# A change to a kernel

A Trainium2 kernel in raw Bass. Each change is traced through the code before it is run; then its result is given, and at the end why.

## The inputs

From the reference program:

~~~python
kernel_name = 'mk_decoder_preln_d2_seqx_r8_4a52e8'
~~~

The reference program's inputs, by name, type and shape:

~~~text
x: float32 [8, 256, 128]
ctx_1024: float32 [8, 256, 128]
L0_attn_ln_w: float32 [128]
L0_attn_ln_b: float32 [128]
L0_attn_W_in: float32 [128, 512]
L0_attn_conv_w: float32 [256, 1, 4]
L0_attn_conv_b: float32 [256]
L0_attn_W_xproj: float32 [256, 136]
L0_attn_W_dt: float32 [8, 256]
L0_attn_b_dt: float32 [256]
L0_attn_A_log: float32 [256, 64]
L0_attn_D: float32 [256]
L0_attn_W_out: float32 [256, 128]
L0_xattn_Wq: float32 [128, 1024]
L0_xattn_Wk: float32 [128, 1024]
L0_xattn_Wv: float32 [128, 1024]
L0_xattn_Wk_ip: float32 [128, 1024]
L0_xattn_Wv_ip: float32 [128, 1024]
L0_xattn_Wk_ap: float32 [128, 1024]
L0_xattn_Wv_ap: float32 [128, 1024]
L0_xattn_Wo: float32 [1024, 128]
L0_xattn_bo: float32 [128]
L0_xattn_rel_k: float32 [33, 64]
L0_xattn_rel_v: float32 [33, 64]
L0_xattn_alpha: float32 []
L0_xattn_beta: float32 []
L0_ffn_shared_up: float32 [512, 128]
L0_ffn_shared_gate: float32 [512, 128]
L0_ffn_shared_down: float32 [128, 512]
L0_ffn_routed_up: float32 [7, 512, 128]
L0_ffn_routed_gate: float32 [7, 512, 128]
L0_ffn_routed_down: float32 [7, 128, 512]
L0_ffn_router_w: float32 [7, 128]
L1_attn_Wq: float32 [128, 128]
L1_attn_bq: float32 [128]
L1_attn_Wk: float32 [128, 128]
L1_attn_bk: float32 [128]
L1_attn_Wv: float32 [128, 128]
L1_attn_bv: float32 [128]
L1_attn_temperature: float32 [16, 1, 1]
L1_xattn_wq: float32 [128, 128]
L1_xattn_wk: float32 [128, 128]
L1_xattn_wv: float32 [128, 128]
L1_xattn_wo: float32 [128, 128]
L1_ffn_w_fc: float32 [512, 128]
L1_ffn_b_fc: float32 [512]
L1_ffn_w_proj: float32 [128, 512]
L1_ffn_b_proj: float32 [128]
~~~

## The kernel

This version passes the check below. Parts that the changes do not touch are left out, as marked.

~~~python
import numpy as np
from contextlib import ExitStack
import concourse.bass as bass
import concourse.mybir as mybir
F32 = mybir.dt.float32
BF16 = mybir.dt.bfloat16
ALU = mybir.AluOpType
ACT = mybir.ActivationFunctionType
AX_X = mybir.AxisListType.X
P = 128
B, L, D = 8, 256, 128
TILES = B * 2
TOK = B * L
BANK = 512
EPS = 1e-5
class Chain:
    def __init__(self, engine, sem):
        self.engine, self.sem, self.count = engine, sem, 0
# ... lines 19 to 24 left out
    def sem(name):
        taken.append(nc.alloc_semaphore(name=prefix + name))
        return taken[-1]
# ... lines 28 to 34 left out
class Norm:
    def __init__(self, sb, sem, squares):
        self.neg_mean, self.var, self.rs = (sb(n, [P, TILES]) for n in ("neg_mean", "var", "rs"))
        self.mhalf, self.squares = sb("mhalf", [P, TILES]), squares
        self.sum_done, self.mean_ready, self.squared, self.rs_step, self.rs_ready, self.xn_ready = (sem(n) for n in (
            "sum_done", "mean_ready", "squared", "rs_step", "rs_ready", "xn_ready"))
def norm_means(nc, dve, norm, x):
    for q in range(4):
        r = slice(4 * q, 4 * q + 4)
        nc.vector.tensor_reduce(norm.neg_mean[:, r], x[:, r, :], AX_X, ALU.add).then_inc(norm.sum_done, 1)
        dve.wait_ge(norm.sum_done, q + 1)
        nc.vector.tensor_scalar(norm.neg_mean[:, r], norm.neg_mean[:, r], -1.0 / D, None, ALU.mult)\
            .then_inc(norm.mean_ready, 1)
def norm_squares(nc, act, norm, x):
    for t in range(TILES):
        if t % 4 == 0:
            act.wait_ge(norm.mean_ready, t // 4 + 1)
        ins = nc.scalar.activation(norm.squares[:, t, :], x[:, t, :], ACT.Square, bias=norm.neg_mean[:, t:t + 1],
                                   accum_out=norm.var[:, t:t + 1])
        if t % 4 == 3:
            ins.then_inc(norm.squared, 1)
def norm_rsqrt_quarter(nc, pool, norm, q):
    r = slice(4 * q, 4 * q + 4)
    nc.gpsimd.tensor_scalar(norm.rs[:, r], norm.var[:, r], 1.0 / D, EPS, ALU.mult, ALU.add).then_inc(norm.rs_step, 1)
    pool.wait_ge(norm.rs_step, q + 2)
    nc.gpsimd.tensor_tensor(norm.rs[:, r], norm.rs[:, r], norm.mhalf[:, r], ALU.pow).then_inc(norm.rs_ready, 1)
def norm_rsqrt(nc, pool, norm):
    nc.gpsimd.memset(norm.mhalf[:], -0.5).then_inc(norm.rs_step, 1)
    for q in range(4):
        pool.wait_ge(norm.squared, q + 1)
        norm_rsqrt_quarter(nc, pool, norm, q)
def norm_apply(nc, dve, norm, x, xn):
    for t in range(TILES):
        if t % 4 == 0:
            dve.wait_ge(norm.mean_ready, t // 4 + 1)
            dve.wait_ge(norm.rs_ready, t // 4 + 1)
        ins = nc.vector.tensor_scalar(xn[:, t, :], x[:, t, :], norm.neg_mean[:, t:t + 1], norm.rs[:, t:t + 1],
                                      ALU.add, ALU.mult)
        if t % 4 == 3:
            ins.then_inc(norm.xn_ready, 1)
def after(engine, sem, count):
    if not isinstance(count, int) or count > 0:
        engine.wait_ge(sem, count)
def mamba_stage(nc, io, x_res):
# ... lines 79 to 89 left out
    with ExitStack() as ctx:
        def sb(name, shape, dt=F32):
            return ctx.enter_context(nc.sbuf_tensor("m_" + name, shape, dt))
        sem = stage_semaphores(nc, ctx, "m_")
        ident = sb("ident", [P, P])
# ... lines 95 to 118 left out
        banks = ctx.enter_context(nc.psum_tensor("m_banks", [P, 8, BANK], F32))
        pairs = [banks[:, 2 * i:2 * i + 2, :].rearrange("p a n -> p (a n)") for i in range(4)]
        xn = work[2][:, 0:TOK].rearrange("p (n d) -> p n d", d=D)
        squares = work[3][:, 0:TOK].rearrange("p (n d) -> p n d", d=D)
        xn_t = work[3][:, 0:TOK]
        norm = Norm(sb, sem, squares)
# ... lines 125 to 137 left out
        loaded = sem("loaded")
# ... lines 139 to 156 left out
        block = ctx.enter_context(nc.Block())
        LOADS = [(ident, "ident"), (w_in, "m_w_in"), (ln_wb, "m_ln"), (cols_in, "m_cols"), (w_bc, "m_w_bc"),
# ... lines 159 to 171 left out
        def _(sp):
            for dst, src in LOADS:
                sp.dma_start(dst[:], io[src]).then_inc(loaded, 16)
            for h in range(2):
                cols = slice(h * HALF, (h + 1) * HALF)
                sp.wait_ge(low_copied, h + 1)
                sp.dma_start(b_dram[:, cols], low[RANK:, cols]).then_inc(b_stored[h], 16)
            def fetch(quarter, j, n, slot):
                after(sp, bx_ready, n - (B_DEEP - 1))
                sp.dma_start(b_rows[:, slot, :],
                             b_dram[bass.ds(j, 1), quarter * QUARTER:(quarter + 1) * QUARTER]
                             .to_broadcast([P, QUARTER])).then_inc(b_loaded[slot], 16)
            for quarter in range(QUARTERS):
                if quarter % 2 == 0:
                    sp.wait_ge(b_stored[quarter // 2], 16)
                steps(nc.sync, fetch, quarter, B_DEEP, B_DEEP)
        @block.gpsimd
        def _(pool):
            chain = Chain(pool, pool_step)
            nc.gpsimd.memset(norm.mhalf[:], -0.5).then_inc(norm.rs_step, 1)
            pool.wait_ge(norm.rs_step, 1)
            for q in range(4):
                r = slice(4 * q, 4 * q + 4)
                pool.wait_ge(norm.squared, q + 1)
                nc.gpsimd.tensor_scalar(rs2[:, r], norm.var[:, r], (1.0 + EPS) / D, EPS * EPS, ALU.mult, ALU.add)\
                    .then_inc(rs2_step, 1)
                pool.wait_ge(rs2_step, q + 1)
                nc.gpsimd.tensor_tensor(rs2[:, r], rs2[:, r], norm.mhalf[:, r], ALU.pow).then_inc(rs2_ready, 1)
            chain.link(nc.gpsimd.tensor_scalar(norm.rs[:], norm.var[:], 1.0 / D, EPS, ALU.mult, ALU.add))
            chain.link(nc.gpsimd.tensor_tensor(norm.rs[:], norm.rs[:], norm.mhalf[:], ALU.pow))
            nc.gpsimd.tensor_scalar(keep[:], norm.rs[:], 1.0, 1.0, ALU.mult, ALU.add).then_inc(kept_step, 1)
            nc.gpsimd.tensor_tensor(shift[:], norm.rs[:], norm.neg_mean[:], ALU.mult).then_inc(kept_step, 1)
            pool.wait_ge(scan_setup, 1)
            def weigh(quarter, j, n, slot):
                cols = slice(quarter * QUARTER, (quarter + 1) * QUARTER)
                after(pool, scanned, n - 1)
                pool.wait_ge(b_loaded[slot], (n - slot) * (16 // B_DEEP) + 16)
                nc.gpsimd.tensor_tensor(bx[slot % 2].rearrange("p (k n) -> p k n", k=CT), du[:, :, cols],
                                        over_k(b_rows[:, slot, :]), ALU.mult).then_inc(bx_ready, 1)
            for quarter in range(QUARTERS):
                steps(nc.gpsimd, weigh, quarter, B_DEEP, B_DEEP)
        @block.scalar
        def _(act):
            norm_squares(nc, act, norm, x_res[:])
            act.wait_ge(loaded, 16 * len(LOADS))
            act.wait_ge(pad_zeroed, 2)
            act.wait_ge(norm.squared, 4)
            def turned_copy(q):
                act.wait_ge(turned, q + 1)
                nc.scalar.activation(
                    xn_t[:, q * BANK:(q + 1) * BANK].rearrange("p (b r h) -> p b h r", b=2, h=2),
                    banks[:, q, :].rearrange("p (b h r) -> p b h r", b=2, h=2), ACT.Identity,
                    scale=ln_wb[:, 0:1], bias=ln_wb[:, 1:2]).then_inc(xnt_ready[1], 1)
# ... lines 225 to 318 left out
        def _(dve):
# ... lines 320 to 325 left out
            dve.wait_ge(loaded, 16 * len(LOADS))
            for q in range(4):
# ... lines 328 to 331 left out
                ins.then_inc(norm.xn_ready, 1)
# ... lines 333 to 438 left out
        def _(pe):
            pe.wait_ge(loaded, 16 * len(LOADS))
            def turn(half):
                for t in range(8 * half, 8 * half + 8):
                    if t % 4 == 0:
                        pe.wait_ge(norm.xn_ready, t // 4 + 1)
# ... lines 445 to 564 left out
def cross_attention_stage(nc, io, x_res):
    H, DH, MAXREL = 16, 64, 16
# ... lines 567 to 571 left out
    PAIRS = H // 2
# ... lines 573 to 576 left out
    DEEP = 4
    LAG = 3
    Q_DEEP = 8
    with ExitStack() as ctx:
        def sb(name, shape, dt=F32):
            return ctx.enter_context(nc.sbuf_tensor("c_" + name, shape, dt))
        sem = stage_semaphores(nc, ctx, "c_")
        ident = sb("ident", [P, P])
        weights = sb("weights", [P, 7, INNER])
        band = weights[0:TEXT].rearrange("p a n -> p (a n)")[:, 0:NEAR * DH].rearrange("p (i d) -> p i d", d=DH)
        w_q, w_k, w_v = weights[:, 0, :], weights[:, 1:4, :], weights[:, 4:7, :]
        w_o = sb("w_o", [P, PAIRS, D])
# ... lines 589 to 600 left out
        ctx_t = sb("ctx_t", [P, L])
        k_ip = sb("k_ip", [P, PAIRS, B * IMG])
        v_ip_dram = nc.dram_tensor("c_v_ip_scratch", (B * IMG, INNER), F32, kind="Internal").ap()
        v_ap_dram = nc.dram_tensor("c_v_ap_scratch", (B * FAR, INNER), F32, kind="Internal").ap()
# ... lines 605 to 624 left out
        banks = ctx.enter_context(nc.psum_tensor("c_banks", [P, 8, BANK], F32))
# ... lines 626 to 630 left out
        loaded, kv_loaded = sem("loaded"), sem("kv_loaded")
# ... lines 632 to 646 left out
        y_done, y_added = sem("y_done"), sem("y_added")
# ... lines 648 to 652 left out
        block = ctx.enter_context(nc.Block())
        xn = q_b[:].rearrange("p a n -> p (a n)").rearrange("p (n d) -> p n d", d=D)
        norm = Norm(sb, sem, k_b[:].rearrange("p a n -> p (a n)").rearrange("p (n d) -> p n d", d=D))
        LOADS = [(ident, "ident"), (w_o, "c_wo"), (bias_o, "c_bo"), (rel_k, "c_rel_k"),
# ... lines 657 to 671 left out
        def _(sp):
            sp.dma_start(w_q, io["c_weights"][:, 0, :]).then_inc(loaded, 16)
            for dst, src in LOADS:
                sp.dma_start(dst[:], io[src]).then_inc(loaded, 16)
            sp.dma_start(far_in, io["c_ctx"][:, 0::2, :]).then_inc(far_loaded, 16)
            sp.dma_start(weights[:, 1:7, :], io["c_weights"][:, 1:7, :]).then_inc(kv_loaded, 16)
            def load(b, slot, last=False):
                for c in range(2):
                    after(sp, pj_done[c], (b - 1) * UNITS + 1)
                sp.dma_start(ctx_in[:], io["c_ctx"][:, bass.ds(2 * b, 2), :]).then_inc(ctx_loaded, 16)
                if isinstance(b, int) and b == 0:
                    for i, (r0, r1) in enumerate(FAR_ROWS):
                        sp.wait_ge(far_kept, i + 2)
                        dst = v_ip_dram if r0 is None else v_ap_dram[r0:r1, :]
                        sp.dma_start(dst, far_v[i][0:r1 - (r0 or 0), :]).then_inc(far_stored, 16)
# ... lines 687 to 696 left out
        def _(pool):
            norm_rsqrt(nc, pool, norm)
            pool.wait_ge(norm.xn_ready, 4)
            pool.wait_ge(loaded, 16 * (len(LOADS) + 1))
# ... lines 701 to 739 left out
        def _(act):
# ... lines 741 to 746 left out
            act.wait_ge(loaded, 16 * (len(LOADS) + 1))
# ... lines 748 to 757 left out
            for pair in range(PAIRS):
                if pair in FAR_AT:
                    keep_far(FAR_AT[pair])
                act.wait_ge(near_q, 2 * pair + 1)
# ... lines 762 to 766 left out
            def copy_projected(b, slot, step):
# ... lines 768 to 774 left out
                elif step <= 4:
                    k = pj[0].rearrange("p (a n) -> p a n", a=2)
                    nc.scalar.activation(k_of[slot][:, 4 * i:4 * i + 2, 0:TEXT], k[:, :, 0:TEXT], ACT.Identity,
                                         bias=rel_k0[:])
# ... lines 779 to 792 left out
            def body(b, slot, last=False):
                for n in range(H + LAG + 1):
                    if n < H:
                        act.wait_ge(max_done, b * H + (n + 1))
                        after(act, turned, b * H + (n + 1 - DEEP))
                        for a in range(2):
                            for seg, (k0, k1) in enumerate(SEG):
                                ins = nc.scalar.activation(e_b[:, n % DEEP, a, k0:k1], s_bank[n % 2][:, a, k0:k1], ACT.Exp,
                                                           bias=nmax[:, n % DEEP, a, seg:seg + 1],
                                                           accum_out=z_sum[:, n % DEEP, a, seg:seg + 1])
# ... lines 803 to 805 left out
                    if n >= LAG + 2 and (n - LAG) % 2 == 0:
                        pair = (n - LAG - 2) // 2
                        if pair == 0:
                            after(act, y_done, b)
                        act.wait_ge(out_done, b * H + (2 * pair + 2))
# ... lines 811 to 825 left out
        def _(dve):
            norm_means(nc, dve, norm, x_res[:])
            norm_apply(nc, dve, norm, x_res[:], xn)
            dve.wait_ge(loaded, 16 * (len(LOADS) + 1))
# ... lines 830 to 843 left out
            for pair in range(PAIRS):
                dve.wait_ge(near_q, 2 * pair + 2)
# ... lines 846 to 883 left out
            def add_y(b):
                dve.wait_ge(y_done, b + 1)
                x_b = x_res[:, bass.ds(2 * b, 2), :]
                nc.vector.tensor_tensor(x_b, x_b, y_bank.rearrange("p (a n) -> p a n", a=2), ALU.add)\
                    .then_inc(y_added, 1)
# ... lines 889 to 938 left out
        def _(pe):
            pe.wait_ge(loaded, 16 * (len(LOADS) + 1))
# ... lines 941 to 944 left out
            for t in range(TILES):
                if t % 4 == 0:
                    pe.wait_ge(norm.xn_ready, t // 4 + 1)
# ... lines 948 to 952 left out
            def project_far(step):
# ... lines 954 to 960 left out
                else:
                    r0, r1 = FAR_ROWS[step - 1]
                    src = far_ip if r0 is None else far_ap[:, r0:r1]
# ... lines 964 to 976 left out
            def project(b, step):
# ... lines 978 to 984 left out
                for c in range(2):
# ... lines 986 to 990 left out
                    elif step <= 2:
                        for a in range(2):
                            pair = 4 * i + 2 * c + a
                            ins = nc.tensor.matmul(pj[c][:, a * L:(a + 1) * L], w_q[:, pair * P:(pair + 1) * P],
                                                   xb[:, bass.ds(b, 1), :], start=True, stop=True)
                    elif step <= 4:
                        for a in range(2):
                            pair = 4 * i + 2 * c + a
# ... lines 999 to 1036 left out
            def body(b, slot, last=False):
# ... lines 1038 to 1042 left out
                for n in range(H + LAG + 1):
# ... lines 1044 to 1065 left out
                    if n > LAG:
                        m = n - LAG - 1
                        pe.wait_ge(t_copied, b * H + (m + 1))
                        pair = m // 2
# ... lines 1070 to 1095 left out
            pe.wait_ge(y_added, B)
# ... lines 1097 to 1111 left out
def turn_tiles(nc, pe, src, ident, dst, done, ready=None):
    for t in range(TILES):
        if ready and t % 4 == 0:
            pe.wait_ge(ready, t // 4 + 1)
        ins = nc.tensor.transpose(dst[:, t // 4, (t % 4) * P:(t % 4 + 1) * P], src[:, t, :], ident)
        if t % 4 == 3:
            ins.then_inc(done, 1)
def experts_stage(nc, io, x_res):
# ... lines 1120 to 1125 left out
    ROW = D + 1
    RING, W_RING, Y_RING = 3, 4, 6
    PAD_ROUND = 1.5 * 2.0 ** 23 * GROUP
    with ExitStack() as ctx:
        def sb(name, shape, dt=F32):
            return ctx.enter_context(nc.sbuf_tensor("e_" + name, shape, dt))
        sem = stage_semaphores(nc, ctx, "e_")
        x_sorted = nc.dram_tensor("e_x_sorted", (SLOTS, ROW), F32, kind="Internal").ap()
        y_pairs = nc.dram_tensor("e_y_pairs", (2 * TOK + SLOTS, D), F32, kind="Internal").ap()
        ident, below, ones = (sb(n, [P, P]) for n in ("ident", "below", "ones"))
# ... lines 1136 to 1141 left out
        xn = [sb(f"xn{j}", [P, TILES, ROW]) for j in range(2)]
        norm = Norm(sb, sem, sb("squares", [P, TILES, D]))
# ... lines 1144 to 1152 left out
        before, owner = sb("before", [P, GROUPS, E - 1]), sb("owner", [P, GROUPS])
# ... lines 1154 to 1162 left out
        banks = ctx.enter_context(nc.psum_tensor("e_banks", [P, 8, BANK], F32))
        loaded, dve_step, filled = sem("loaded"), sem("dve_step"), sem("filled")
# ... lines 1165 to 1169 left out
        gu_done, silu_done, h_done, down_done, y_added = (sem(n) for n in (
# ... lines 1171 to 1178 left out
        block = ctx.enter_context(nc.Block())
        LOADS = [(ident, "ident"), (rank, "e_rank"), (w_router, "e_router"), (below, "e_below"), (first, "e_first"),
                 (starts, "e_starts"), (ids, "e_ids"), (lane, "e_lane")]
        @block.sync
        def _(sp):
            for dst, src in LOADS:
                sp.dma_start(dst[:], io[src]).then_inc(loaded, 16)
            for i, name in enumerate(("e_gate", "e_up", "e_down")):
                sp.dma_start(w_shared[:, i, :], io[name][0]).then_inc(shared_loaded, 16)
            sp.dma_start(x_sorted.rearrange("(p n) r -> p (n r)", p=P), io["e_fill"]).then_inc(filled, 16)
            sp.wait_ge(scattered, 2 * TILES * 16)
            for i in range(GROUPS):
                after(sp, row_ready, i - RING + 1)
                sp.dma_start(rows[:, i % RING, :, :],
                             x_sorted[i * GROUP:(i + 1) * GROUP, :].rearrange("(h p) r -> p h r", p=P))\
                    .then_inc(row_loaded[i % RING], 16)
            for i in range(Y_RING):
                sp.wait_ge(y_stored[i], 32 * len(range(i, GROUPS, Y_RING)))
            for q in range(4):
                for j in range(2):
                    start = j * TOK + q * BANK
                    sp.dma_start(y_back[:, j, 4 * q:4 * q + 4, :],
                                 y_pairs[start:start + BANK, :].rearrange("(t p) d -> p t d", p=P))\
                        .then_inc(y_loaded[q], 16)
        @block.gpsimd
        def _(pool):
# ... lines 1205 to 1207 left out
            pool.wait_ge(norm.xn_ready, 4)
# ... lines 1209 to 1215 left out
            for t in range(TILES):
                for j in range(2):
                    nc.gpsimd.indirect_dma_start(
                        x_sorted[:, :], bass.IndirectOffsetOnAxis(ap=place_i[j][:, t:t + 1], axis=0),
                        xn[j][:, t, :], None).then_inc(scattered, 16)
# ... lines 1221 to 1234 left out
        def _(act):
# ... lines 1236 to 1239 left out
            act.wait_ge(loaded, 16 * len(LOADS))
            act.wait_ge(norm.xn_ready, 4)
            for j in range(2):
                nc.scalar.activation(xn[j][:, :, D], ids[:, j, :], ACT.Copy).then_inc(xn_copied, 1)
            nc.scalar.activation(xn[1][:, :, 0:D], xn[0][:, :, 0:D], ACT.Copy).then_inc(xn_copied, 1)
# ... lines 1245 to 1271 left out
        def _(dve):
# ... lines 1273 to 1277 left out
            dve.wait_ge(loaded, 16 * len(LOADS))
# ... lines 1279 to 1316 left out
            def find_owners():
                chain.link(nc.vector.tensor_tensor(before[:], starts[:],
                                                   ends[:, 1:E].unsqueeze(1).to_broadcast([P, GROUPS, E - 1]), ALU.is_ge))
                chain.link(nc.vector.tensor_reduce(owner[:], before[:], AX_X, ALU.add))
                chain.link(nc.vector.tensor_scalar(owner[:], owner[:], E - 2.0, float(P), ALU.min, ALU.mult))
                nc.vector.tensor_scalar(w_row[:], owner[:], lane[:, 0:1], None, ALU.add).then_inc(owners_ready, 1)
            def add_shared(c):
                dve.wait_ge(down_done, c + 1)
                nc.vector.tensor_tensor(x_res[:, 4 * c:4 * c + 4, :],
                                        banks[:, 4 + c % 2, :].rearrange("p (t d) -> p t d", d=D),
                                        x_res[:, 4 * c:4 * c + 4, :], ALU.add).then_inc(y_added, 1)
# ... lines 1328 to 1357 left out
            chain.link(nc.vector.tensor_reduce(total[:], expo[:], AX_X, ALU.add))
            chain.link(nc.vector.reciprocal(total[:], total[:]))
            chain.link(nc.vector.tensor_tensor(expo[:], expo[:], bcast(total[:], E), ALU.mult))
            for j in range(2):
                chain.link(nc.vector.tensor_tensor(hit[:], expo[:], best[j][:], ALU.mult))
                chain.link(nc.vector.tensor_reduce(share[:, j, :], hit[:], AX_X, ALU.add))
# ... lines 1364 to 1369 left out
            for q in range(4):
                r = slice(4 * q, 4 * q + 4)
# ... lines 1372 to 1379 left out
        @block.tensor
        def _(pe):
            pe.wait_ge(loaded, 16 * len(LOADS))
            def turn(q):
                pe.wait_ge(norm.xn_ready, q + 1)
                for t in range(4):
                    ins = nc.tensor.transpose(banks[:, q, t * P:(t + 1) * P], xn[0][:, 4 * q + t, 0:D], ident[:])
# ... lines 1387 to 1409 left out
            def down(c):
                pe.wait_ge(h_done, c * FT + FT)
                after(pe, y_added, c - 1)
# ... lines 1413 to 1434 left out
            def turn_rows(i):
                pe.wait_ge(row_loaded[i % RING], 16 * (i // RING + 1))
                after(pe, row_ready, i - 1)
                for h in range(2):
                    ins = nc.tensor.transpose(banks[:, 4 + i % 2, h * P:(h + 1) * P], rows[:, i % RING, h, 0:D], ident[:])
# ... lines 1440 to 1462 left out
            pe.wait_ge(y_added, CH)
# ... lines 1464 to 1472 left out
def channel_attention_stage(nc, io, x_res, context):
    H, DH = 16, 8
    PIECES = 3
    STACK = PIECES * PIECES * DH
    DEEP, LAG = 6, 5
    with ExitStack() as ctx:
        def sb(name, shape, dt=F32):
# ... lines 1480 to 1486 stand in the diff
        temp = sb("temp", [P, 1])
        xn = sb("xn", [P, TILES, D])
        norm = Norm(sb, sem, sb("squares", [P, TILES, D]))
        xn_t = sb("xn_t", [P, TOK])
# ... lines 1491 to 1493 left out
        pieces = sb("pieces", [P, B, 2 * PIECES, L], BF16)
        k_stack, v_stack = (sb(n, [STACK, 2, H, L], BF16) for n in ("k_stack", "v_stack"))
# ... lines 1496 to 1503 stand in the diff
        y_bank = [banks[:, DEEP + i, 0:L] for i in range(2)]
        def xn_t_heads(q):
# ... lines 1506 to 1508 left out
        loaded, q_zeroed = sem("loaded"), sem("q_zeroed")
        turned, xnt_ready = sem("turned"), [sem("xnt_ready0"), sem("xnt_ready1")]
# ... lines 1511 to 1516 stand in the diff
        stacked = [[sem(f"stacked{i}_{g}") for g in range(2)] for i in range(2)]
        scored, max_done, exp_done, z_done, q_scaled, out_done, y_added = (sem(n) for n in (
            "scored", "max_done", "exp_done", "z_done", "q_scaled", "out_done", "y_added"))
        block = ctx.enter_context(nc.Block())
        LOADS = [(ident, "ident"), (w_q, "h_wq"), (w_kv, "h_wkv"), (b_q, "h_bq"), (b_kv, "h_bkv"), (temp, "h_temp")]
        HEADS = B * H
        @block.sync
# ... lines 1524 to 1530 stand in the diff
                sp.wait_ge(split_done, b + 1)
                sp.dma_start(piece_dram[b].rearrange("i p n -> p i n"), pieces[:, b, :, :]).then_inc(stored[b], 16)
                sp.wait_ge(stored[b], 16)
                after(sp, scored, (b - 1) * H)
                rows = piece_dram[b].rearrange("i (d g h) n -> g (i d) (h n)", g=2, h=H // 2)
                for g in range(2):
                    heads = slice(g * (H // 2), (g + 1) * (H // 2))
                    for i in range(PIECES):
                        sp.dma_start(v_stack[i * PIECES * DH:(i + 1) * PIECES * DH, slot, heads, :]
                                     .rearrange("p h n -> p (h n)"),
                                     rows[g, PIECES * DH:2 * PIECES * DH, :]).then_inc(stacked[slot][g], 16)
                        for j in range(PIECES):
                            at = (i * PIECES + j) * DH
                            sp.dma_start(k_stack[at:at + DH, slot, heads, :].rearrange("p h n -> p (h n)"),
                                         rows[g, i * DH:(i + 1) * DH, :]).then_inc(stacked[slot][g], 16)
        @block.gpsimd
        def _(pool):
            chain = Chain(pool, pool_step)
            norm_rsqrt(nc, pool, norm)
            def split(b, step):
# ... lines 1551 to 1556 left out
                elif step == 2:
                    chain.link(nc.gpsimd.tensor_copy(part[:, :, 1, :], rest[:]))
                else:
# ... lines 1560 to 1565 stand in the diff
                if b == 0:
                    nc.gpsimd.memset(q_heads[:], 0.0).then_inc(q_zeroed, 1)
                    pool.wait_ge(q_zeroed, 1)
            pool.wait_ge(q_ready, 4)
            for n in range(HEADS):
                b, m = n // H, n % H
                pool.wait_ge(z_done, n + 1)
                after(pool, out_done, n + 1 - H)
                nc.gpsimd.tensor_tensor(q_heads[:, :, m, m * DH:(m + 1) * DH], q_t[:, 2 * b:2 * b + 2, m::H],
# ... lines 1575 to 1580 stand in the diff
            act.wait_ge(loaded, 16 * len(LOADS))
            for q in (1, 3):
                act.wait_ge(turned, q + 1)
                nc.scalar.activation(xn_t_heads(q), turned_heads(q), ACT.Copy).then_inc(xnt_ready[1], 1)
            for q in range(4):
                act.wait_ge(q_done, q + 1)
                nc.scalar.activation(q_t[:, 4 * q:4 * q + 4, :], banks[:, 4 + q, :].rearrange("p (a r) -> p a r", a=4),
                                     ACT.Identity, bias=b_q[:]).then_inc(q_ready, 1)
            for q in range(4):
                act.wait_ge(a_turned, q + 1)
                nc.scalar.activation(a_ctx_t[:, q * BANK:(q + 1) * BANK], banks[:, q, :], ACT.Copy).then_inc(a_ctx_ready, 1)
            for g in range(4):
                act.wait_ge(a_tok_done, g + 1)
                nc.scalar.activation(a_k_tok[:].rearrange("p h (b d) -> p b h d", d=D)[:, 2 * g:2 * g + 2, :, :],
                                     banks[:, 4 + g, :].rearrange("p (b h d) -> p b h d", b=2, h=2), ACT.Copy)\
                    .then_inc(a_tok_ready, 1)
            for n in range(4):
# ... lines 1598 to 1603 stand in the diff
                after(act, z_done, n + 1 - DEEP)
                for a in range(2):
# ... lines 1606 to 1611 stand in the diff
            norm_apply(nc, dve, norm, x_res[:], xn[:])
            dve.wait_ge(loaded, 16 * len(LOADS))
            for q in (0, 2):
# ... lines 1615 to 1625 left out
                                               op0=ALU.mult, op1=ALU.add).then_inc(kv_ready, 1)
            def add_y(b):
                dve.wait_ge(out_done, b * H + H)
# ... lines 1629 to 1634 stand in the diff
                nc.vector.reciprocal(z_inv[:, n % DEEP, :], z_sum[:, n % DEEP, :]).then_inc(z_done, 1)
            for n in range(HEADS):
                dve.wait_ge(scored, n + 1)
                after(dve, exp_done, n + 1 - DEEP)
                nc.vector.tensor_reduce(nmax[:, n % DEEP, :], s_bank[n % DEEP], AX_X, ALU.max, negate=True)\
                    .then_inc(max_done, 1)
                if n >= 3:
# ... lines 1642 to 1650 stand in the diff
            turn_tiles(nc, pe, xn, ident[:], banks, turned, norm.xn_ready)
            def project_kv(b):
                after(pe, kv_ready, 2 * (b - 3))
# ... lines 1654 to 1663 left out
            for q in range(4):
                nc.tensor.matmul(banks[:, 4 + q, :], w_q[:], xn_t[:, q * BANK:(q + 1) * BANK], start=True, stop=True)\
                    .then_inc(q_done, 1)
            for b in range(1, B):
# ... lines 1668 to 1674 stand in the diff
                for i in range(4):
                    t = 4 * g + i
                    ins = nc.tensor.matmul(banks[:, 4 + g, i * D:(i + 1) * D], a_ctx_t[:, t * P:(t + 1) * P], a_w_k[:],
# ... lines 1678 to 1680 left out
            for n in range(4):
                for half in range(2):
                    ins = nc.tensor.matmul(banks[:, n, :], a_dft[:, half, n // 2, :],
# ... lines 1684 to 1687 left out
            def read_out(n):
                b, m = n // H, n % H
                pe.wait_ge(q_scaled, n + 1)
                if m == 0:
                    after(pe, y_added, b - 1)
# ... lines 1693 to 1696 left out
            for n in range(HEADS):
# ... lines 1698 to 1705 left out
                if n >= LAG:
                    read_out(n - LAG)
            for n in range(HEADS - LAG, HEADS):
                read_out(n)
def correlation_stage(nc, io, x_res, context):
    H, DH = 16, 8
    LAGS, KEPT = L, int(np.floor(np.log(L)))
    C = B * D
    with ExitStack() as ctx:
# ... lines 1715 to 1730 stand in the diff
        q_tok, q_f = sb("q_tok", [P, 2, C]), sb("q_f", [P, 2, C])
        prod = sb("prod", [P, 3, C])
# ... lines 1733 to 1743 left out
        banks = ctx.enter_context(nc.psum_tensor("a_banks", [P, 8, BANK], F32))
        loaded, cross_ready, dve_step = (sem(n) for n in ("loaded", "cross_ready", "dve_step"))
        x_turned, xt_ready, tok_done, tok_ready = (sem(n) for n in ("x_turned", "xt_ready", "tok_done", "tok_ready"))
# ... lines 1747 to 1749 left out
            "prod_ready", "corr_done", "corr_copied", "top_done"))
        max_done = sem("max_done")
# ... lines 1752 to 1769 stand in the diff
                    .then_inc(f_ready[1], 1)
            for q in range(4):
                act.wait_ge(v_done, q + 1)
                nc.scalar.activation(v_tok[:, 4 * q:4 * q + 4, :], banks[:, 6 + q % 2, :].rearrange("p (a d) -> p a d", a=4),
                                     ACT.Copy).then_inc(v_ready, 1)
            for b in range(B):
                act.wait_ge(corr_done, b + 1)
                after(act, top_done, b - 3)
                nc.scalar.activation(corr[:, b % 4, :], banks[:, b % 4, 0:LAGS], ACT.Copy).then_inc(corr_copied, 1)
            for q in range(4):
                act.wait_ge(vo_done, q + 1)
                nc.scalar.activation(v_out[:, 4 * q:4 * q + 4, :], banks[:, 6 + q % 2, :].rearrange("p (a d) -> p a d", a=4),
                                     ACT.Copy).then_inc(vo_ready, 1)
            act.wait_ge(soft_in, 1)
            nc.scalar.activation(soft[:], soft[:], ACT.Exp).then_inc(soft_done, 1)
            act.wait_ge(mix_turned, 2)
            nc.scalar.activation(mix_t[:, 4:8, :], banks[:, 5, :].rearrange("p (b d) -> p b d", b=4), ACT.Copy)\
                .then_inc(mt_ready, 1)
# ... lines 1788 to 1795 stand in the diff
            for g in range(4):
                dve.wait_ge(tok_done, g + 1)
# ... lines 1798 to 1804 left out
            nc.vector.tensor_tensor(prod[:, 0, :], q_f[:, 0, :], k_f[:, 0, :], ALU.mult).then_inc(prod_ready, 1)
            nc.vector.tensor_tensor(cross[:], q_f[:, 0, :], k_f[:, 1, :], ALU.mult).then_inc(cross_ready, 1)
            dve.wait_ge(f_ready[1], 2)
            chain.link(nc.vector.tensor_tensor(prod[:, 2, :], q_f[:, 1, :], k_f[:, 0, :], ALU.mult))
            nc.vector.tensor_tensor(prod[:, 1, :], q_f[:, 1, :], k_f[:, 1, :], ALU.mult).then_inc(prod_ready, 1)
# ... lines 1810 to 1824 left out
            chain.link(nc.vector.tensor_reduce(total[:], soft[:], AX_X, ALU.add))
            chain.link(nc.vector.reciprocal(total[:], total[:]))
            chain.link(nc.vector.tensor_tensor(soft[:], soft[:], bcast(total[:], KEPT), ALU.mult))
            dve.wait_ge(loaded, 16 * len(LOADS))
# ... lines 1829 to 1833 left out
            chain.link(nc.vector.tensor_reduce(shares[:], spread[:, :, :, 0:KEPT], AX_X, ALU.add))
# ... lines 1835 to 1837 left out
            chain.link(nc.vector.tensor_reduce(rolled[:], spread[:], AX_X, ALU.add))
# ... lines 1839 to 1846 left out
            for q in range(4):
                dve.wait_ge(y_done, q + 1)
                x_q = x_res[:, 4 * q:4 * q + 4, :]
# ... lines 1850 to 1857 stand in the diff
                    ins = nc.tensor.matmul(banks[:, 4 + g, t % 4 * D:(t % 4 + 1) * D], xn_t[:, t * P:(t + 1) * P], w_q[:],
                                           start=True, stop=True)
                ins.then_inc(tok_done, 1)
            pe.wait_ge(tok_ready, 4)
            for n in range(4):
                for half in range(2):
                    ins = nc.tensor.matmul(banks[:, n, :], dft_x[:, half, n // 2, :],
# ... lines 1865 to 1870 stand in the diff
                    ins = nc.tensor.matmul(banks[:, 6 + q % 2, t % 4 * D:(t % 4 + 1) * D], ctx_t[:, t * P:(t + 1) * P], w_v[:],
                                           start=True, stop=True)
# ... lines 1873 to 1875 left out
            for b in range(B):
                after(pe, corr_copied, b - 3)
                for i in range(3):
                    ins = nc.tensor.matmul(banks[:, b % 4, 0:LAGS], prod[:, i, b * D:(b + 1) * D], inverse[:, i, :],
# ... lines 1880 to 1882 left out
            for q in range(4):
                after(pe, vo_ready, q - 1)
                for t in range(4 * q, 4 * q + 4):
                    ins = nc.tensor.matmul(banks[:, 6 + q % 2, t % 4 * D:(t % 4 + 1) * D], v_tok[:, t, :], w_o[:],
# ... lines 1887 to 1889 left out
            for b in range(B):
                ins = nc.tensor.transpose(banks[:, 4 + b // 4, (b % 4) * D:(b % 4 + 1) * D], mix[:, b, :], ident[:])
# ... lines 1892 to 1901 left out
def quantized_ffn_stage(nc, io, x_res):
# ... lines 1903 to 1910 left out
    with ExitStack() as ctx:
        def sb(name, shape, dt=F32):
            return ctx.enter_context(nc.sbuf_tensor("f_" + name, shape, dt))
        sem = stage_semaphores(nc, ctx, "f_")
# ... lines 1915 to 1919 left out
        xn = sb("xn", [P, TILES, D])
        norm = Norm(sb, sem, sb("squares", [P, TILES, D]))
        xn_q = sb("xn_q", [P, TILES, D], BF16)
        xn_t = sb("xn_t", [P, TOK], BF16)
# ... lines 1924 to 1928 left out
        banks = ctx.enter_context(nc.psum_tensor("f_banks", [P, 6, BANK], F32))
        banks_b = ctx.enter_context(nc.psum_tensor("f_banks_b", [P, 2, 2 * BANK], BF16))
        loaded, dve_step = sem("loaded"), sem("dve_step")
        wq_ready, w_turned, w_ready, xq_ready, x_turned, xt_ready = (sem(n) for n in (
            "wq_ready", "w_turned", "w_ready", "xq_ready", "x_turned", "xt_ready"))
        fc_done, fc_ready, gelu_done, amax_ready, shifted, hq_ready, h_turned, ht_ready, y_done, y_added = (
            sem(n) for n in ("fc_done", "fc_ready", "gelu_done", "amax_ready", "shifted", "hq_ready", "h_turned",
                             "ht_ready", "y_done", "y_added"))
        x_biased = sem("x_biased")
        block = ctx.enter_context(nc.Block())
        LOADS = [(w_fc, "f_wfc"), (w_pr, "f_wpr"), (ident_b, "f_ident"), (b_fc, "f_bfc"), (b_pr, "f_bpr")]
        def blocks(ap):
            return ap.rearrange("p (k c) -> p k c", c=BLK)
        @block.sync
        def _(sp):
            for dst, src in LOADS:
                sp.dma_start(dst[:], io[src]).then_inc(loaded, 16)
        @block.gpsimd
        def _(pool):
            norm_rsqrt(nc, pool, norm)
            pool.wait_ge(loaded, 16 * len(LOADS))
            pool.wait_ge(norm.xn_ready, 4)
            nc.gpsimd.tensor_tensor(x_res[:], x_res[:], b_pr[:].unsqueeze(1).to_broadcast([P, TILES, D]), ALU.add)\
                .then_inc(x_biased, 1)
            for t in range(STEPS):
                pool.wait_ge(amax_ready, t + 1)
                h = blocks(act_h[:, t % 3, :])
                nc.gpsimd.tensor_tensor(h, h, bcast(amax_h[:, t % 3, :], BLK), ALU.add).then_inc(shifted, 1)
        @block.scalar
        def _(act):
            norm_squares(nc, act, norm, x_res[:])
            act.wait_ge(w_turned, 1)
            nc.scalar.activation(w_fc_t[:], banks_b[:, 0, 0:FF], ACT.Copy).then_inc(w_ready, 1)
            act.wait_ge(w_turned, 2)
            nc.scalar.activation(w_pr_t[:], banks_b[:, 1, 0:FF].rearrange("p (f n) -> p f n", f=FT), ACT.Copy)\
                .then_inc(w_ready, 1)
            for t in range(STEPS + 3):
                if t < STEPS:
                    act.wait_ge(fc_ready, t + 1)
                    after(act, hq_ready, t - 2)
                    nc.scalar.activation(act_h[:, t % 3, :], fc[:, t % 2, :], ACT.Gelu).then_inc(gelu_done, 1)
                if t > 2:
                    m = t - 3
                    act.wait_ge(h_turned, m + 1)
                    after(act, y_done, m - 1)
                    nc.scalar.activation(h_t[:, m % 2, :], banks_b[:, m % 2, :], ACT.Copy).then_inc(ht_ready, 1)
        @block.vector
        def _(dve):
# ... lines 1977 to 1982 left out
            def quantize(src, dst, amax):
                chain.link(nc.vector.tensor_reduce(amax, src, AX_X, ALU.max, apply_absolute_value=True))
                chain.link(magic(amax))
                chain.link(nc.vector.tensor_tensor(src, src, bcast(amax, BLK), ALU.add))
                return nc.vector.tensor_tensor(dst, src, bcast(amax, BLK), ALU.subtract)
            norm_means(nc, dve, norm, x_res[:])
            dve.wait_ge(loaded, 16 * len(LOADS))
# ... lines 1990 to 1992 left out
            norm_apply(nc, dve, norm, x_res[:], xn[:])
            for q in range(2):
                r = slice(8 * q, 8 * q + 8)
                dve.wait_ge(norm.xn_ready, 2 * q + 2)
                quantize(blocks(xn[:, r, :].rearrange("p t d -> p (t d)")),
                         blocks(xn_q[:, r, :].rearrange("p t d -> p (t d)")),
                         amax_x[:, r, :].rearrange("p t k -> p (t k)")).then_inc(xq_ready, 1)
            for q in range(2):
                dve.wait_ge(x_turned, q + 1)
                nc.vector.tensor_copy(xn_t[:, q * 1024:(q + 1) * 1024], banks_b[:, q, :]).then_inc(xt_ready, 1)
            for t in range(STEPS + 4):
# ... lines 2004 to 2009 left out
                if 1 <= t <= STEPS:
                    m = t - 1
                    dve.wait_ge(gelu_done, m + 1)
                    chain.link(nc.vector.tensor_reduce(amax_h[:, m % 3, :], blocks(act_h[:, m % 3, :]), AX_X, ALU.max,
# ... lines 2014 to 2022 left out
                if t >= 4:
# ... lines 2024 to 2026 left out
                    nc.vector.tensor_tensor(x_res[:, 2 * m:2 * m + 2, :], x_res[:, 2 * m:2 * m + 2, :],
                                            banks[:, 4 + m % 2, 0:2 * D].rearrange("p (a n) -> p a n", a=2), ALU.add)\
                        .then_inc(y_added, 1)
        @block.tensor
        def _(pe):
            pe.wait_ge(loaded, 16 * len(LOADS))
# ... lines 2033 to 2039 left out
            for t in range(TILES):
# ... lines 2041 to 2043 left out
                if t % 8 == 7:
                    ins.then_inc(x_turned, 1)
            pe.wait_ge(xt_ready, 2)
            for t in range(STEPS + 4):
# ... lines 2048 to 2061 left out
                if t >= 4:
                    m = t - 4
                    pe.wait_ge(ht_ready, m + 1)
                    after(pe, y_added, m - 1)
# ... lines 2066 to 2071 left out
def decoder(nc, io, out):
# ... lines 2073 to 2075 left out
    with ExitStack() as ctx:
        x_res = ctx.enter_context(nc.sbuf_tensor("x_res", [P, TILES, D], F32))
        x_rows = x_res[:].rearrange("p (b h) d -> p b (h d)", h=2)
        with ExitStack() as step:
            x_loaded = step.enter_context(nc.semaphore("x_loaded"))
            block = step.enter_context(nc.Block())
            @block.sync
            def _(sp):
                sp.dma_start(x_rows, rows(io["x"])).then_inc(x_loaded, 16)
                sp.wait_ge(x_loaded, 16)
# ... lines 2086 to 2093 stand in the diff
        with ExitStack() as step:
            x_stored = step.enter_context(nc.semaphore("x_stored"))
            block = step.enter_context(nc.Block())
            @block.sync
            def _(sp):
                sp.dma_start(rows(out), x_rows).then_inc(x_stored, 16)
                sp.wait_ge(x_stored, 16)
def lay_out(i):
# ... lines 2102 to 2111 left out
    o["ident"] = np.eye(128, dtype=np.float32)
# ... lines 2113 to 2125 left out
    o["c_ctx"] = a["ctx_1024"].reshape(16, 128, 128).transpose(1, 0, 2)
# ... lines 2127 to 2152 left out
    for n in ("wq", "wk"):
        o["a_" + n] = a["L1_xattn_" + n].reshape(128, 16, 8).transpose(0, 2, 1).reshape(128, 128)
    o["a_wv"], o["a_wo"] = a["L1_xattn_wv"], a["L1_xattn_wo"]
# ... lines 2156 to 2159 left out
    o["a_dft_x"] = parts.reshape(128, 2, 2, 128).astype(np.float32)
    o["a_dft_ctx"] = parts.reshape(2, 128, 2, 128).transpose(1, 0, 2, 3).astype(np.float32)
# ... lines 2162 to 2165 left out
    o["a_inverse"] = np.stack([inv_cos, inv_second, inv_sin], axis=1).astype(np.float32)
# ... lines 2167 to 2177 left out
def kernel(**inputs):
# ... lines 2179 to 2182 left out
    for name, array in lay_out(inputs).items():
        arrays["in_" + name] = np.ascontiguousarray(array)
        io[name] = nc.dram_tensor("in_" + name, array.shape, mybir.dt.from_np(array.dtype), kind="ExternalInput").ap()
# ... lines 2186 to 2191 left out
~~~

## The check

Each version is built for the chip and then run in the instruction-level simulator with its race detector on. The run must end, and the outputs must be finite and agree with the reference within bounds. A version can fail by a data race, a semaphore race, a deadlock, NaN or inf, wrong values, a read of memory that it has not written, or a refusal by the build. The simulator fills memory that was never written with NaN and refuses most reads of bytes that still belong to an earlier tile. The race detector takes semaphore waits and drains, with what follows from them, as order. Queue order serves between TensorE's matmuls and transposes, except in the row-tile case below; on another engine it does not order a compute instruction's write after an earlier compute instruction's read, whatever the distance. It also counts as data races, when nothing orders them, two engines on one PSUM bank and 32-partition quadrant, reads included; two matmuls from different row tiles of one tiling mode into one bank and quadrant; and two Pool instructions in which different Q7 cores both read or both write the same 16 partitions, the cores being counted from each operand's start partition. A wait on an engine's compute instruction covers its earlier compute instructions. Most reads of SBUF or PSUM bytes last written under another tensor's name are refused, padding included.

## Change 1, to the kernel above

~~~diff
--- before.py
+++ after.py
@@ -1480,7 +1480,7 @@
             return ctx.enter_context(nc.sbuf_tensor("h_" + name, shape, dt))
         sem = stage_semaphores(nc, ctx, "h_")
         piece_dram = nc.dram_tensor("h_piece_scratch", (B, 2 * PIECES, P, L), BF16, kind="Internal").ap()
-        ident = sb("ident", [P, P])
+        a_ctx_t, a_k_f, a_xn, ident, a_w_q, a_dft_x = context
         w_q, w_kv = sb("w_q", [P, D]), sb("w_kv", [P, 2 * D])
         b_q, b_kv = sb("b_q", [P, 1]), sb("b_kv", [P, 2 * D])
         b_v_temp = sb("b_v_temp", [P, D])
@@ -1496,8 +1496,9 @@
         q_heads = sb("q_heads", [P, 2, H, P])
         e_b = sb("e_b", [P, DEEP, 2, L])
         nmax, z_sum, z_inv = (sb(n, [P, DEEP, 2]) for n in ("nmax", "z_sum", "z_inv"))
-        a_ctx_t, a_k_f = context
         a_ctx_in, a_k_tok = sb("a_ctx_in", [P, TILES, D]), sb("a_k_tok", [P, 2, B * D])
+        ln_mean, ln_var, ln_rs = (sb(n, [P, TILES]) for n in ("ln_mean", "ln_var", "ln_rs"))
+        ln_squares = sb("ln_squares", [P, 2, D])
         a_w_k, a_dft = sb("a_w_k", [P, D]), sb("a_dft", [P, 2, 2, P])
         banks = ctx.enter_context(nc.psum_tensor("h_banks", [P, 8, BANK], F32))
         s_bank = [banks[:, i, :].rearrange("p (a n) -> p a n", a=2) for i in range(DEEP)]
@@ -1511,6 +1512,8 @@
         q_done, q_ready, kv_done, kv_ready, bias_ready = (sem(n) for n in (
             "q_done", "q_ready", "kv_done", "kv_ready", "bias_ready"))
         pool_step, split_done = sem("pool_step"), sem("split_done")
+        ln_summed, ln_mean_ready, ln_squared, ln_step, ln_rs_ready = (sem(n) for n in (
+            "ln_summed", "ln_mean_ready", "ln_squared", "ln_step", "ln_rs_ready"))
         a_loaded, a_turned, a_ctx_ready, a_tok_done, a_tok_ready, a_f_done, a_f_ready = (sem(n) for n in (
             "a_loaded", "a_turned", "a_ctx_ready", "a_tok_done", "a_tok_ready", "a_f_done", "a_f_ready"))
         stored = [sem(f"stored{b}") for b in range(B)]
@@ -1524,7 +1527,7 @@
         def _(sp):
             for dst, src in LOADS:
                 sp.dma_start(dst[:], io[src]).then_inc(loaded, 16)
-            for dst, src in ((a_ctx_in, "c_ctx"), (a_w_k, "a_wk"), (a_dft, "a_dft_ctx")):
+            for dst, src in ((a_ctx_in, "c_ctx"), (a_w_k, "a_wk"), (a_dft, "a_dft_ctx"), (a_w_q, "a_wq"), (a_dft_x, "a_dft_x")):
                 sp.dma_start(dst[:], io[src]).then_inc(a_loaded, 16)
             for b in range(B):
                 slot = b % 2
@@ -1560,6 +1563,12 @@
                     nc.gpsimd.tensor_tensor(part[:, :, 2, :], rest[:], part[:, :, 1, :], ALU.subtract)\
                         .then_inc(split_done, 1)
                     pool.wait_ge(split_done, b + 1)
+            def invert_deviation(b):
+                r = slice(2 * b, 2 * b + 2)
+                pool.wait_ge(ln_squared, b + 1)
+                nc.gpsimd.tensor_scalar(ln_rs[:, r], ln_var[:, r], 1.0 / D, EPS, ALU.mult, ALU.add).then_inc(ln_step, 1)
+                pool.wait_ge(ln_step, b + 1)
+                nc.gpsimd.tensor_tensor(ln_rs[:, r], ln_rs[:, r], norm.mhalf[:, r], ALU.pow).then_inc(ln_rs_ready, 1)
             for b in range(2):
                 for step in range(4):
                     split(b, step)
@@ -1575,6 +1584,9 @@
                                         bcast(z_inv[:, n % DEEP, :], DH), ALU.mult).then_inc(q_scaled, 1)
                 if m % 4 == 3 and b + 2 < B:
                     split(b + 2, m // 4)
+                if m == 8 and b > 0:
+                    invert_deviation(b - 1)
+            invert_deviation(B - 1)
         @block.scalar
         def _(act):
             norm_squares(nc, act, norm, x_res[:])
@@ -1598,6 +1610,13 @@
                 act.wait_ge(a_f_done, n + 1)
                 nc.scalar.activation(a_k_f[:, n // 2, (n % 2) * BANK:(n % 2 + 1) * BANK], banks[:, n, :], ACT.Copy)\
                     .then_inc(a_f_ready, 1)
+            def deviations(b):
+                act.wait_ge(ln_mean_ready, b + 1)
+                after(act, ln_squared, b)
+                for t in range(2 * b, 2 * b + 2):
+                    ins = nc.scalar.activation(ln_squares[:, t % 2, :], x_res[:, t, :], ACT.Square, bias=ln_mean[:, t:t + 1],
+                                               accum_out=ln_var[:, t:t + 1])
+                ins.then_inc(ln_squared, 1)
             for n in range(HEADS):
                 act.wait_ge(max_done, n + 1)
                 after(act, out_done, n + 1 - DEEP)
@@ -1606,6 +1625,9 @@
                     ins = nc.scalar.activation(e_b[:, n % DEEP, a, :], s_bank[n % DEEP][:, a, :], ACT.Exp,
                                                bias=nmax[:, n % DEEP, a:a + 1], accum_out=z_sum[:, n % DEEP, a:a + 1])
                 ins.then_inc(exp_done, 1)
+                if n % H == 10 and n > H:
+                    deviations(n // H - 1)
+            deviations(B - 1)
         @block.vector
         def _(dve):
             norm_means(nc, dve, norm, x_res[:])
@@ -1629,6 +1651,18 @@
                 x_b = x_res[:, 2 * b:2 * b + 2, :]
                 nc.vector.tensor_tensor(x_b, x_b, y_bank[b % 2].rearrange("p (a n) -> p a n", a=2), ALU.add)\
                     .then_inc(y_added, 1)
+                dve.wait_ge(y_added, b + 1)
+                nc.vector.tensor_reduce(ln_mean[:, 2 * b:2 * b + 2], x_b, AX_X, ALU.add).then_inc(ln_summed, 1)
+            def scale_mean(b):
+                r = slice(2 * b, 2 * b + 2)
+                dve.wait_ge(ln_summed, b + 1)
+                nc.vector.tensor_scalar(ln_mean[:, r], ln_mean[:, r], -1.0 / D, None, ALU.mult).then_inc(ln_mean_ready, 1)
+            def normalize(b):
+                dve.wait_ge(ln_mean_ready, b + 1)
+                dve.wait_ge(ln_rs_ready, b + 1)
+                for t in range(2 * b, 2 * b + 2):
+                    nc.vector.tensor_scalar(a_xn[:, t, :], x_res[:, t, :], ln_mean[:, t:t + 1], ln_rs[:, t:t + 1],
+                                            ALU.add, ALU.mult)
             def invert(n):
                 dve.wait_ge(exp_done, n + 1)
                 after(dve, q_scaled, n + 1 - DEEP)
@@ -1642,9 +1676,15 @@
                     invert(n - 3)
                 if n % H == LAG + 2 and n > H:
                     add_y(n // H - 1)
+                if n % H == LAG + 3 and n > H:
+                    scale_mean(n // H - 1)
+                if n % H == LAG + 9 and n > H:
+                    normalize(n // H - 1)
             for n in range(HEADS - 3, HEADS):
                 invert(n)
             add_y(B - 1)
+            scale_mean(B - 1)
+            normalize(B - 1)
         @block.tensor
         def _(pe):
             pe.wait_ge(loaded, 16 * len(LOADS))
@@ -1668,7 +1708,7 @@
                 project_kv(b)
             pe.wait_ge(kv_ready, 2 * B)
             pe.wait_ge(q_ready, 4)
-            pe.wait_ge(a_loaded, 48)
+            pe.wait_ge(a_loaded, 80)
             turn_tiles(nc, pe, a_ctx_in, ident[:], banks, a_turned)
             for g in range(4):
                 pe.wait_ge(a_ctx_ready, g + 1)
@@ -1715,16 +1755,12 @@
         def sb(name, shape, dt=F32):
             return ctx.enter_context(nc.sbuf_tensor("a_" + name, shape, dt))
         sem = stage_semaphores(nc, ctx, "a_")
-        ident = sb("ident", [P, P])
-        w_q, w_v, w_o = (sb(n, [P, D]) for n in ("w_q", "w_v", "w_o"))
-        dft_x = sb("dft_x", [P, 2, 2, P])
+        w_v, w_o = (sb(n, [P, D]) for n in ("w_v", "w_o"))
         inverse = sb("inverse", [P, 3, LAGS])
         lag_iota = sb("lag_iota", [P, DH])
         roll = sb("roll", [P, DH, DH])
         head_cols = sb("head_cols", [P, H])
-        xn = sb("xn", [P, TILES, D])
-        norm = Norm(sb, sem, sb("squares", [P, TILES, D]))
-        ctx_t, k_f = context
+        ctx_t, k_f, xn, ident, w_q, dft_x = context
         xn_t = sb("xn_t", [P, TOK])
         v_tok = sb("v_tok", [P, TILES, D])
         v_out = sb("v_out", [P, TILES, D])
@@ -1752,18 +1788,14 @@
         soft_in, soft_done, mix_ready, mix_turned, mt_ready, y_done = (sem(n) for n in (
             "soft_in", "soft_done", "mix_ready", "mix_turned", "mt_ready", "y_done"))
         block = ctx.enter_context(nc.Block())
-        LOADS = [(ident, "ident"), (w_q, "a_wq"), (dft_x, "a_dft_x"), (w_v, "a_wv"), (inverse, "a_inverse"),
+        LOADS = [(w_v, "a_wv"), (inverse, "a_inverse"),
                  (w_o, "a_wo"), (lag_iota, "a_iota"), (roll, "a_roll"), (head_cols, "a_heads")]
         @block.sync
         def _(sp):
             for dst, src in LOADS:
                 sp.dma_start(dst[:], io[src]).then_inc(loaded, 16)
-        @block.gpsimd
-        def _(pool):
-            norm_rsqrt(nc, pool, norm)
         @block.scalar
         def _(act):
-            norm_squares(nc, act, norm, x_res[:])
             for n in (2, 3):
                 act.wait_ge(f_done, n + 1)
                 nc.scalar.activation(q_f[:, 1, (n % 2) * BANK:(n % 2 + 1) * BANK], banks[:, n, :], ACT.Copy)\
@@ -1788,8 +1820,6 @@
         @block.vector
         def _(dve):
             chain = Chain(dve, dve_step)
-            norm_means(nc, dve, norm, x_res[:])
-            norm_apply(nc, dve, norm, x_res[:], xn[:])
             for q in range(4):
                 dve.wait_ge(x_turned, q + 1)
                 nc.vector.tensor_copy(xn_t[:, q * BANK:(q + 1) * BANK], banks[:, q, :]).then_inc(xt_ready, 1)
@@ -1850,8 +1880,7 @@
                 chain.link(nc.vector.tensor_tensor(x_q, x_q, banks[:, q, :].rearrange("p (a n) -> p a n", a=4), ALU.add))
         @block.tensor
         def _(pe):
-            pe.wait_ge(loaded, 16 * len(LOADS))
-            turn_tiles(nc, pe, xn, ident[:], banks, x_turned, norm.xn_ready)
+            turn_tiles(nc, pe, xn, ident[:], banks, x_turned)
             for g in range(4):
                 pe.wait_ge(xt_ready, g + 1)
                 for t in range(4 * g, 4 * g + 4):
@@ -1865,6 +1894,7 @@
                                            q_tok[:, half, (n % 2) * BANK:(n % 2 + 1) * BANK],
                                            start=(half == 0), stop=(half == 1))
                 ins.then_inc(f_done, 1)
+            pe.wait_ge(loaded, 16 * len(LOADS))
             for q in range(4):
                 after(pe, v_ready, q - 1)
                 for t in range(4 * q, 4 * q + 4):
@@ -2086,8 +2116,9 @@
         for stage in STAGES:
             stage(nc, io, x_res)
         with ExitStack() as pair:
-            context = [pair.enter_context(nc.sbuf_tensor("a_ctx_t", [P, TOK], F32)),
-                       pair.enter_context(nc.sbuf_tensor("a_k_f", [P, 2, B * D], F32))]
+            context = [pair.enter_context(nc.sbuf_tensor("a_" + name, shape, F32)) for name, shape in (
+                ("ctx_t", [P, TOK]), ("k_f", [P, 2, B * D]), ("xn", [P, TILES, D]), ("ident", [P, P]), ("w_q", [P, D]),
+                ("dft_x", [P, 2, 2, P]))]
             channel_attention_stage(nc, io, x_res, context)
             correlation_stage(nc, io, x_res, context)
         quantized_ffn_stage(nc, io, x_res)
~~~

### Trace

**1. Hunks in order.**
- Channel stage: `ident` now comes from `context` with `a_xn`, `a_w_q`, `a_dft_x`. New `ln_mean`, `ln_var`, `ln_rs` [128,16] and `ln_squares` [128,2,128].
- Five semaphores: `ln_summed`, `ln_mean_ready`, `ln_squared`, `ln_step`, `ln_rs_ready`.
- SP: two more DMAs on `a_loaded`; PE waits for 80 in place of 48.
- Pool: `invert_deviation` at m == 8, b > 0, and once after the loop.
- ACT: `deviations` at n % 16 == 10, n > 16, and once after.
- DVE: `add_y` also sums; `scale_mean` at n % 16 == 8, `normalize` at n % 16 == 14, each also after the loop.
- Correlation stage: local `ident`, `w_q`, `dft_x`, `xn`, `norm` go; LOADS shrinks to six; the Pool block, norm calls and PE's first `loaded` wait go, and that wait returns before the `w_v` matmuls.
- `decoder`: six context tensors.

**2. Names, shapes and space.** The context list is ctx_t, k_f, xn, ident, w_q, dft_x. Channel unpacks `a_ctx_t, a_k_f, a_xn, ident, a_w_q, a_dft_x` and correlation unpacks `ctx_t, k_f, xn, ident, w_q, dft_x`: same order. `io["a_dft_x"]` is (128,2,2,128), matching [P,2,2,P]; "a_wq" is 128×128. The prefixed names are no longer allocated again by correlation's `sb`.

Growth in the channel stage is 8192 + 512 + 2048 + 1024 + 192 = 11968 bytes. The full total cannot be formed because lines 1491 to 1493 are left out. The printed tensors come to about 166 KiB with the growth, against about 208 KiB usable in the Trainium skill's SBUF page. No overflow shows.

**3. Loads.** SP issues five DMAs with +16 each on `a_loaded`, so 80 is the full sum and no partial completion can meet it. PE waits for it before `turn_tiles(nc, pe, a_ctx_in, ...)`, and PE is the only printed reader of `w_q` and `dft_x` in correlation. `ident` is still in channel's LOADS, behind `pe.wait_ge(loaded, 16 * len(LOADS))`. Those bytes are therefore written, under the same tensor, before PE reads them.

**4. DVE sum and mean, b = 0.** At n = 23 (LAG + 2 = 7), `add_y(0)` waits for `out_done` 16, adds into `x_res[:, 0:2, :]` and increments `y_added` to 1. Is the reduction reading an unfinished add? `dve.wait_ge(y_added, b + 1)` stands between. The reduction of [P,2,128] over X gives [P,2], matching `ln_mean[:, 0:2]`. At n = 24 `scale_mean(0)` waits for `ln_summed` 1 before its in-place multiply. Each b uses its own two columns, so no older reader is overwritten.

**5. ACT squares.** At n = 26 `deviations(0)` waits for `ln_mean_ready` 1, and that DVE increment covers the earlier x_res add. Tiles t = 0, 1 use slots 0, 1 of `ln_squares`. At b = 1 the slots are rewritten. Is that write unordered with the former write? `after(act, ln_squared, b)` waits for 1, and an ACT increment covers the earlier instruction too. `ln_var` columns are distinct, and the increment is on the last activation. Bias is a [P,1] fp32 operand, legal on ScalarE.

**6. Pool inversion.** At n = 24 Pool waits for `ln_squared` 1, writes `ln_rs[:, 0:2]`, waits for `ln_step` 1, then raises to `norm.mhalf`. `ln_step` has only these increments, one per b, so value b + 1 is exact. `mhalf` was set in `norm_rsqrt`, whose later `rs_step` waits include that memset, and nothing writes it again. All operands start at partition 0 in SBUF, so each Q7 core stays on its own partitions and PSUM is not touched.

**7. Can Pool's stop at n = 24 close a cycle?** Pool has already issued q_scaled 25. It needs ACT past exp 26. ACT at 26 needs `max_done` 27, `out_done` 21 and `z_done` 21.
- `out_done` 21 is `read_out(20)`, PE iteration 25, needing q_scaled 21: available.
- `z_done` 21 is `invert(20)` at DVE n = 23, needing `exp_done` 21 and q_scaled 15.
- `max_done` 27 is DVE n = 26. Before it, `invert(22)` needs `exp_done` 23 and q_scaled 17, and `add_y(0)` needs `out_done` 16, from PE iteration 20.
- Scores 26 come after `read_out(20)` on PE, again q_scaled 21. Lines 1698 to 1705 are left out; their waits are unchanged.

So Pool's count of 25 suffices for every printed demand. SP's stacks for b = 1 need `split_done` 2, from the prologue.

**8. DVE at n = 30.** `normalize(0)` needs `ln_rs_ready` 1. ACT reaches `deviations(0)` on max 26, already issued by DVE, and Pool then finishes. The preceding `invert(27)` needs `exp_done` 28, which ACT gives after its deviations, whose mean came from DVE n = 24. No backward wait appears.

Middle trip, b = 4: Pool stops at n = 88 in inversion 4, ACT's matching call is at n = 90, and DVE's mean was at n = 88. The distances are the same, and `split` for batch 5 was done during batch 3.

**9. Last trip.** In-loop calls reach batch 6 (n = 119, 120, 122, 126; Pool n = 120). After the loops DVE does `add_y(7)`, `scale_mean(7)`; ACT `deviations(7)` needs `ln_mean_ready` 8 and `ln_squared` 7; Pool needs `ln_squared` 8; `normalize(7)` needs `ln_rs_ready` 8. Counts close and the chain runs one way. The tensor_scalar in `normalize` takes two fp32 [P,1] scalars, and both waits cover its operands.

**10. `a_xn` across the stage boundary.** The writes of `normalize` carry no increment, and PE in correlation reads `xn` with no wait: `turn_tiles(..., x_turned)` has `ready=None`. What orders them? The stages are separate `nc.Block()`s; the Trainium skill does not describe the block's end. The old code offers evidence: the final `add_y(B - 1)` wrote x_res, its last `y_added` had no printed waiter, and the next stage's `norm_means` read x_res on DVE with no semaphore, where queue order alone does not make a read after a write safe. That version is stated to pass the detector, so the boundary completes DVE work. That the same boundary orders PE after DVE is supported by the reuse of bank and SBUF space by different engines between stages. This is the weakest link, but not a printed fault.

**11. Correlation without the early `loaded` wait.** The first PE work uses xn, ident, w_q, dft_x only. `w_v`, `inverse`, `w_o` are used after the moved wait of 96. DVE has its own wait at `dve.wait_ge(loaded, 16 * len(LOADS))`; lines 1810 to 1824 are left out. ACT's first wait is `f_done` 3. PE overwrites banks 0–3 only after `xt_ready` 4 and `tok_ready` 4. No printed line uses the removed `norm`; lines 1733 to 1743 are left out.

**12. Values.** Mean is −sum/128, the variance sum is scaled by 1/D plus EPS and raised to −0.5, then (x − mean)·rs: the same arithmetic as `norm_apply`, on x_res after that batch's add, which nothing changes before correlation's final add.

**13. Weighing.** No certain fault was found. The riskiest new access is PE's read of `xn` in correlation, closed by the stage boundary inferred in step 10; within the stage, Pool's stop at m == 8 is closed by q_scaled already standing at 25. The forecast is a pass, with a data race at the boundary as the remaining doubt.

Verdict before the run: it passes the check (chance of passing: 86 in 100).

### Result

The version passed the check. It also gave the right result on a Trainium2 chip.

## Why change 1 passed

A near version deadlocked:

~~~text
DeadlockException: Deadlock detected!
simulate(): machine quiescent with 42 timeline(s) still parked — deadlock:
  core 0 I-12001: parked on SemWait { wait: SyncWait { sync_type: semaphore, id: 118, ant_name: Some("h_split_done"), wait_mode: sem_ge_imm, wait_value: Some(4), wait_reg: None }, receive_overhead_ns: 0 }
  core 0 I-12265: parked on SemWait { wait: SyncWait { sync_type: semaphore, id: 146, ant_name: Some("h_z_done"), wait_mode: sem_ge_imm, wait_value: Some(29), wait_reg: None }, receive_overhead_ns: 8 }
[cut]
~~~

From that version to this one:

~~~diff
--- before.py
+++ after.py
@@ -1585,5 +1585,5 @@
                 if m % 4 == 3 and b + 2 < B:
                     split(b + 2, m // 4)
-                if m == 12 and b > 0:
+                if m == 8 and b > 0:
                     invert_deviation(b - 1)
             invert_deviation(B - 1)
~~~

The weak spot is the ring between Pool and DVE. DVE's `normalize(0)` at n = 30 waits for `ln_rs_ready` 1, which Pool gives only inside `invert_deviation(0)`. Pool gets there only after its own `pool.wait_ge(z_done, n + 1)` for that iteration, and `z_done` n + 1 comes from DVE's `invert(n)`, issued three iterations later by `invert(n - 3)`.

With `if m == 8 and b > 0:` Pool calls it at n = 24, after `z_done` 25. That comes from DVE n = 27, before the stop at n = 30. The other input, `ln_squared` 1, follows ACT's n = 26 (`max_done` 27, from DVE n = 26). Each wait looks back.

With `m == 12` Pool calls it at n = 28, after `z_done` 29, which DVE gives at n = 31. DVE waits at n = 30 for Pool, and Pool waits for DVE. The message shows I-12265 parked on `h_z_done` 29, exactly that wait. I-12001 on `h_split_done` 4 is SP waiting at b = 3 for a split that Pool finishes at n = 31, so it is a consequence. The cut lines likely include DVE on `ln_rs_ready`.

The rule is in the code: a wait must not need an increment that the same queue issues later. The chip run also gave the right result.

The trace in hindsight. The deciding material is in steps 7 and 8, which recount correctly, but the key link is assumed: "Pool has already issued q_scaled 25" and "Pool then finishes" never say that reaching n = 24 takes `z_done` 25, from DVE n = 27, before `normalize(0)` at n = 30. That margin is what the near version loses. Step 10 inferred order across the block boundary, step 2 could not form the space total, and steps 7 and 11 touched left-out lines. The pass settles the build's space and the detector's view of that boundary; the chip result agrees with it.

To carry over. When a wait is added to one engine of a software-pipelined loop, list every wait that the producing engine must pass before its increment, and check that none of them needs, directly or through other engines, an increment that the waiting engine issues later.
